# A change to a kernel

A Trainium2 kernel in raw Bass. Each change is traced through the code before it is run; then its result is given, and at the end why.

## The inputs

From the reference program:

~~~python
kernel_name = 'mk_recurrent_d2_jaxref_r8_695a0a'
~~~

The reference program's inputs, by name, type and shape:

~~~text
L0_attn_x: float32 [8, 512, 128]
L0_attn_Wq: float32 [128, 128]
L0_attn_Wk: float32 [128, 128]
L0_attn_Wv: float32 [128, 128]
L0_attn_Wo: float32 [128, 128]
L0_attn_bo: float32 [128]
L0_attn_gamma: float32 [128]
L0_attn_beta: float32 [128]
L0_ffn_router_w: float32 [8, 128]
L0_ffn_w1: float32 [8, 512, 128]
L0_ffn_b1: float32 [8, 512]
L0_ffn_w2: float32 [8, 128, 512]
L0_ffn_b2: float32 [8, 128]
L1_attn_Wqkv: float32 [384, 128]
L1_attn_bqkv: float32 [384]
L1_attn_Wd: float32 [128, 128]
L1_attn_bd: float32 [128]
L1_ffn_w_g: float32 [128, 8]
L1_ffn_c_fc: float32 [8, 128, 512]
L1_ffn_c_proj: float32 [8, 512, 128]
~~~

## The kernel

This version passes the check below. Parts that the changes do not touch are left out, as marked.

~~~python
from contextlib import ExitStack
from itertools import count
import concourse.bass as bass
import numpy as np
from concourse import mybir
P = 128
B, L, D = 8, 512, 128
T = B * L
NT = T // P
LT = L // P
E, H = 8, 512
HC = H // P
NH = 16
HD = D // NH
BH = B * NH
CAP = 1280
GROUP = 4
OWN = 8
PRODS = 4
RING = 32
# ... lines 21 to 25 left out
ROWS = len(K_PARTS) * HD
PAD = P // 2 - ROWS
EPS = 1e-5
BIG = -2.0 ** 100
F32 = mybir.dt.float32
# ... lines 31 to 39 stand in the diff
        self.eng, self.sem, self.n = eng, sem, 0
    def __call__(self, ins):
        self.n += 1
        ins.then_inc(self.sem, 1)
        self.eng.wait_ge(self.sem, self.n)
def tensors(nc, ctx):
    sems, stage = [], next(STAGES)
    def sb(name, shape, dt=F32):
        return ctx.enter_context(nc.sbuf_tensor(name, shape, dt))
    def sem(name):
        sems.append(nc.alloc_semaphore(f"{name}_{stage}"))
        return sems[-1]
    def clear():
        if sems:
            nc.clear_and_free_semaphores(sems)
# ... lines 55 to 61 stand in the diff
        stats = sb(name + "stats", [P, NT, 6])
        mv = sb(name + "mv", [P, NT, 2])
        rstd = sb(name + "rstd", [P, NT])
        x_in = [sem(f"{name}x_in{g}") for g in range(B)]
        dve_done, xn_ready = sem(name + "dve_done"), sem(name + "xn_ready")
# ... lines 67 to 72 stand in the diff
                for g in range(B):
                    sp.dma_start(x[:, g * G:(g + 1) * G, :],
                                 x_dram[g].rearrange("(t p) d -> p t d", p=P)).then_inc(x_in[g], 16)
            if loads:
                loads(sp)
        @block.vector
        def _(dve):
            link = Chain(dve, dve_done)
            def statistics(g):
                s = slice(g * G, (g + 1) * G)
                if x_dram is not None:
                    dve.wait_ge(x_in[g], 16)
# ... lines 85 to 90 left out
                nc.vector.tensor_scalar(rstd[:, s], mv[:, s, 1], EPS, None, ALU.add).then_inc(var_ready, 1)
            def scale(g):
                dve.wait_ge(std_ready, g + 1)
                s = slice(g * G, (g + 1) * G)
                link(nc.vector.reciprocal(rstd[:, s], rstd[:, s]))
                for t in range(g * G, (g + 1) * G):
                    last = nc.vector.tensor_scalar(xn[:, t, :], x[:, t, :], mv[:, t, 0:1], rstd[:, t:t + 1],
                                                   ALU.subtract, ALU.mult)
                last.then_inc(xn_ready, 1)
# ... lines 100 to 105 left out
        def _(pe):
# ... lines 107 to 110 left out
            for g in range(B):
# ... lines 112 to 116 left out
                last.then_inc(turned, 1)
# ... lines 118 to 121 left out
        def _(act):
            def root(g):
                act.wait_ge(var_ready, g + 1)
                nc.scalar.activation(rstd[:, g * G:(g + 1) * G], rstd[:, g * G:(g + 1) * G], ACT.Sqrt).then_inc(std_ready, 1)
            root(0)
            for g in range(B):
                if g + 1 < B:
# ... lines 129 to 135 stand in the diff
        eq, eqT = sb("eq", [P, LT, P]), sb("eqT", [P, L])
        v = sb("v", [P, LT, P])
        ctxT, cw = sb("ctxT", [P, P]), sb("cw", [P, P])
        neg_kmax, ksum, rk = sb("neg_kmax", [P, 1]), sb("ksum", [P, 2]), sb("rk", [P, 1])
# ... lines 140 to 142 left out
        k_exp, q_exp, v_copy = sem("k_exp"), sem("q_exp"), sem("v_copy")
        k_turned, q_turned, k_copied, q_copied = sem("k_turned"), sem("q_turned"), sem("k_copied"), sem("q_copied")
        ctx_mm, ctx_copied, cw_mm, cw_copied = sem("ctx_mm"), sem("ctx_copied"), sem("cw_mm"), sem("cw_copied")
        var_ready, std_ready = sem("yvar_ready"), sem("ystd_ready")
# ... lines 147 to 152 stand in the diff
                if b >= 1:
                    pe.wait_ge(k_exp, b)
                nc.tensor.matmul(ps_k[:, :], wk[:, :], xnT[:, b * L:(b + 1) * L], start=True, stop=True).then_inc(k_mm, 1)
                if b >= 1:
# ... lines 157 to 163 left out
            pe.wait_ge(w_in, 16 * 7)
# ... lines 165 to 206 left out
        def _(act):
            for b in range(B):
# ... lines 209 to 227 left out
                for t in range(LT):
                    last = nc.scalar.activation(eq[:, t, :], ps_qv[t // 2][:, (t % 2) * 256:(t % 2) * 256 + P], ACT.Exp,
                                                bias=neg_qmax[:, t:t + 1], accum_out=qsum[:, b % 2, t:t + 1])
# ... lines 231 to 238 left out
        def _(dve):
            link = Chain(dve, dve_done)
# ... lines 241 to 262 left out
            for b in range(B):
# ... lines 264 to 274 left out
                nc.vector.tensor_scalar(cw[:, :], ps_c[:, P:2 * P], rk[:, 0:1], float(D) ** -0.5, ALU.mult,
                                        ALU.mult).then_inc(cw_copied, 1)
# ... lines 277 to 286 left out
                link(nc.vector.tensor_tensor(y, y, row(0), ALU.add))
                for t in range(LT):
                    last = nc.vector.bn_stats(stats[:, t, :], y[:, t, :])
                link(last)
                for t in range(LT):
                    last = nc.vector.bn_aggr(mv[:, b * LT + t, :], stats[:, t, :])
                link(last)
# ... lines 294 to 311 stand in the diff
        logit = sb(name + "logit", [P, NT, E])
        top = sb(name + "top", [P, NT, 8])
        idx = sb(name + "idx", [P, NT, 8], U32)
        idxf = sb(name + "idxf", [P, 2, NT])
        oh = sb(name + "oh", [P, 2, E, NT])
        wt = sb(name + "wt", [P, 2, NT])
        gap = sb(name + "gap", [P, NT])
        cw2 = sb(name + "cw2", [P, E, NT])
        cwT = sb(name + "cwT", [P, 2, P])
        totals = sb(name + "totals", [P, 2, E, NT])
        before = sb(name + "before", [P, 2, E, NT])
        oh_ready = sem(name + "oh_ready")
        gap_ready, gap_exp, dve_done = sem(name + "gap_ready"), sem(name + "gap_exp"), sem(name + "dve_done")
        ranks_mm, cw_ready, cw_turned = sem(name + "ranks_mm"), sem(name + "cw_ready"), sem(name + "cw_turned")
        cw_copied, cw_out = sem(name + "cw_copied"), sem(name + "cw_out")
        block = ctx.enter_context(nc.Block())
        iota8, ones, upper, ident = const["iota8"], const["ones"], const["upper"], const["ident"]
        @block.sync
        def _(sp):
            if loads:
                loads(sp)
            if cwT_dram is not None:
                sp.wait_ge(cw_copied, 1)
                for h in range(2):
                    sp.dma_start(cwT_dram.rearrange("(h e) (t p) -> h (e t) p", h=2, p=P)[h],
                                 cwT[:, h, :]).then_inc(cw_out, 16)
                sp.wait_ge(cw_out, 32)
        @block.tensor
        def _(pe):
            if capacity:
                pe.wait_ge(oh_ready, 1)
                ohf = oh[:, :, :, :].rearrange("p k e t -> p (k e t)")
# ... lines 344 to 352 left out
        def _(act):
            act.wait_ge(gap_ready, 1)
            nc.scalar.activation(gap[:, :], gap[:, :], ACT.Exp).then_inc(gap_exp, 1)
        @block.vector
        def _(dve):
            link = Chain(dve, dve_done)
# ... lines 359 to 370 left out
            last.then_inc(oh_ready, 1)
            dve.wait_ge(oh_ready, 1)
            dve.wait_ge(gap_exp, 1)
# ... lines 374 to 376 left out
            if capacity:
                flat = "p k e t -> p (k e t)"
                dve.wait_ge(ranks_mm, 1)
# ... lines 380 to 387 left out
                link(nc.vector.tensor_tensor(before[:, :, :, :].rearrange(flat), before[:, :, :, :].rearrange(flat), bank[1][:, :], ALU.add))
                link(nc.vector.scalar_tensor_tensor(out=oh[:, :, :, :].rearrange(flat), in0=before[:, :, :, :].rearrange(flat),
                                                    scalar=float(capacity), in1=oh[:, :, :, :].rearrange(flat),
                                                    op0=ALU.is_lt, op1=ALU.mult))
            link(nc.vector.tensor_tensor(cw2[:, :, :], oh[:, 0, :, :], wt[:, 0:1, :].broadcast_to([P, E, NT]), ALU.mult))
            link(nc.vector.tensor_tensor(cw[:, :, :], oh[:, 1, :, :], wt[:, 1:2, :].broadcast_to([P, E, NT]), ALU.mult))
            nc.vector.tensor_tensor(cw[:, :, :], cw[:, :, :], cw2[:, :, :], ALU.add).then_inc(cw_ready, 1)
# ... lines 395 to 518 stand in the diff
        self.nc, self.xnT, self.acc, self.cw, self.h = nc, xnT, acc, cw, hidden
        self.w1_dram, self.w2_dram = w1_dram, w2_dram
        self.up_banks, self.down_bank = up_banks, down_bank
        self.w1 = [sb(f"step_w1_{i}", [P, H]) for i in range(2)]
        self.w2 = [sb(f"step_w2_{i}", [P, HC, D]) for i in range(2)]
        self.term = sb("step_term", [P, 2, LT, D])
        self.w_in = [sem(f"step_w_in{i}") for i in range(2)]
        self.up_mm, self.gelu_done, self.down_mm = sem("step_up_mm"), sem("step_gelu"), sem("step_down_mm")
        self.term_done, self.acc_done = sem("step_term"), sem("step_acc")
    def load_expert(self, sp, e):
        if e >= 2:
            sp.wait_ge(self.down_mm, (e - 1) * self.NC)
        sp.dma_start(self.w1[e % 2][:, :], self.w1_dram[e]).then_inc(self.w_in[e % 2], 16)
        sp.dma_start(self.w2[e % 2][:, :, :], self.w2_dram[e].rearrange("(c p) d -> p c d", p=P)).then_inc(self.w_in[e % 2], 16)
    def up(self, pe, k):
        e, c = divmod(k, self.NC)
        pe.wait_ge(self.w_in[e % 2], 32 * (e // 2 + 1))
        for hc in range(HC):
            if k >= 1:
                pe.wait_ge(self.gelu_done, (k - 1) * HC + hc + 1)
            self.nc.tensor.matmul(self.up_banks[hc][:, :], self.w1[e % 2][:, hc * P:(hc + 1) * P],
                                  self.xnT[:, c * L:(c + 1) * L], start=True, stop=True).then_inc(self.up_mm, 1)
    def down(self, pe, k):
        e = k // self.NC
        pe.wait_ge(self.gelu_done, (k + 1) * HC)
        if k >= 1:
            pe.wait_ge(self.term_done, k)
# ... lines 546 to 550 left out
    def gelu(self, act, k):
        if k >= 2:
            act.wait_ge(self.down_mm, k - 1)
        for hc in range(HC):
            act.wait_ge(self.up_mm, k * HC + hc + 1)
            self.nc.scalar.activation(self.h[k % 2][:, hc, :], self.up_banks[hc][:, :], ACT.Gelu).then_inc(self.gelu_done, 1)
    def weigh(self, act, k):
# ... lines 558 to 566 left out
    def add(self, pool, k):
# ... lines 568 to 575 left out
def combine(nc, name, x, s, acc, out, out_dram, stored, wait, ident, bank):
    with ExitStack() as ctx:
        sb, sem = tensors(nc, ctx)
        g = sb(name + "g", [P, 2, LT, P])
        turned, silu_done, prod_done, done = sem(name + "turned"), sem(name + "silu"), sem(name + "prod"), sem(name + "done")
        block = ctx.enter_context(nc.Block())
        @block.tensor
        def _(pe):
            for b in range(B if ident is not None else 0):
                if b >= 2:
                    pe.wait_ge(silu_done, b - 1)
                for t in range(LT):
                    last = nc.tensor.transpose(bank[b % 2][:, t * P:(t + 1) * P],
                                               acc[:, (b * LT + t) * P:(b * LT + t + 1) * P], ident[:, :])
                last.then_inc(turned, 1)
# ... lines 591 to 602 left out
        def _(dve):
            for b in range(B):
                ts = slice(b * LT, (b + 1) * LT)
                dve.wait_ge(silu_done, b + 1)
                nc.vector.tensor_tensor(g[:, b % 2, :, :], g[:, b % 2, :, :], s[:, ts, :], ALU.mult).then_inc(prod_done, 1)
                dve.wait_ge(prod_done, b + 1)
                nc.vector.tensor_tensor(out[:, ts, :], g[:, b % 2, :, :], x[:, ts, :], ALU.add).then_inc(done, 1)
        @block.sync
        def _(sp):
            for b in range(B):
                sp.wait_ge(done, b + 1)
                sp.dma_start(out_dram[b].rearrange("(t p) d -> p t d", p=P),
                             out[:, b * LT:(b + 1) * LT, :]).then_inc(stored, 16)
            if wait:
                sp.wait_ge(stored, 16 * B)
def project_qkv(nc, xnT, wT, wsT, bias, rot, w_in, bank, k_stack, q_stack, vT_dram):
    with ExitStack() as ctx:
        sb, sem = tensors(nc, ctx)
        part = sb("rot_part", [P, 2, L])
# ... lines 622 to 631 left out
        block = ctx.enter_context(nc.Block())
        @block.gpsimd
        def _(pool):
            nc.gpsimd.memset(pad[:, :], 1.0).then_inc(ones_set, 1)
# ... lines 636 to 715 left out
    bank, big, ident = w["bank"], w["big"], w["ident"]
    with ExitStack() as ctx:
        sb, sem = tensors(nc, ctx)
# ... lines 719 to 732 left out
        prod = sb("prod", [P, PRODS, P])
# ... lines 734 to 740 left out
        steps = ExpertSteps(nc, sb, sem, xnT, acc, w["L1_ffn_c_fc"], w["L1_ffn_c_proj"], w["cw"], hidden,
                            bank[3:7], bank[7])
        with nc.Block() as block:
            @block.sync
            def _(sp):
                sp.dma_start(Rb[:, 0:2, :], w["masks"]).then_inc(c_in, 16)
                for i in range(2):
                    steps.load_expert(sp, i)
            @block.vector
            def _(dve):
                nc.vector.tensor_copy(identb[:, :], ident[:, :])
                nc.vector.memset(Qmax[1][:, :, :], 0.0)
                dve.wait_ge(c_in, 16)
                nc.vector.tensor_copy(masks[:, :, :], Rb[:, 0:2, :])
            @block.gpsimd
            def _(pool):
                nc.gpsimd.memset(Qmax[0][:, :, :], 0.0)
        for I in range(-1, LT):
# ... lines 759 to 765 left out
            def _(pe):
                turn_rows(nc, A, LT - 1, ident, bank[0:2], rows_turned)
            @block.scalar
            def _(act):
                keep_rows(nc, act, Apos, LT - 1, bank[0:2], rows_turned, rows_kept)
# ... lines 771 to 773 left out
    scale = float(HD) ** -0.5
# ... lines 775 to 778 left out
        sb, sem = tensors(nc, ctx)
# ... lines 780 to 787 left out
        block = ctx.enter_context(nc.Block())
# ... lines 789 to 794 left out
            def _(pool):
                for i in range(2):
                    nc.gpsimd.memset(Qexp[i][:, :, :], 0.0)
                nc.gpsimd.memset(Apos[:, :], 1.0)
                nc.gpsimd.memset(one[:, :], 0.0).then_inc(one_cleared, 1)
                pool.wait_ge(one_cleared, 1)
                nc.gpsimd.memset(one[:, HD:HD + 1], 1.0)
# ... lines 802 to 964 left out
        last = nc.tensor.transpose(banks[d // 4][:, (d % 4) * P:(d % 4 + 1) * P], A[:, d, I * P:(I + 1) * P], ident[:, :])
# ... lines 966 to 968 left out
    rows = Apos[:, I * BH * (HD + 1):(I + 1) * BH * (HD + 1)].rearrange("p (b d) -> p d b", d=HD + 1)
# ... lines 970 to 974 left out
def solve_block(nc, I, Ed, Rb, rZ, Pn, prod, A, ident, bank, steps):
    per = steps.NC * E // LT
# ... lines 977 to 980 left out
    with ExitStack() as ctx:
        sb, sem = tensors(nc, ctx)
# ... lines 983 to 985 left out
        block = ctx.enter_context(nc.Block())
        t0 = I * P
        @block.sync
        def _(sp):
            if I:
                for i in range(2):
                    steps.load_expert(sp, 2 * I + i)
        @block.tensor
        def _(pe):
            def turn(g):
                if g >= 2:
                    pe.wait_ge(probs_in, (g - 1) * GROUP)
                keys = -(-(g + 1) * GROUP // 32) * 32
                for i in range(GROUP):
                    last = nc.tensor.transpose(bank[g % 2][:, i * P:i * P + keys], Ed[0:keys, :, g * GROUP + i],
                                               ident[0:keys, 0:keys])
                last.then_inc(probs_turned, 1)
# ... lines 1003 to 1010 left out
        def _(act):
            def copy(g):
                act.wait_ge(probs_turned, g + 1)
                if (g + 1) * GROUP > RING:
                    act.wait_ge(row_done, HD * ((g + 1) * GROUP - RING - 1))
                for i in range(GROUP):
                    r = g * GROUP + i
                    nc.scalar.activation(Pn[:, r % RING, 0:r + 1], bank[g % 2][:, i * P:i * P + r + 1], ACT.Copy,
                                         scale=rZ[:, r:r + 1]).then_inc(probs_in, 1)
# ... lines 1020 to 1028 left out
        def _(pool):
            def own_terms(g):
                ts = slice(t0 + g * OWN, t0 + (g + 1) * OWN)
                first = g * OWN % RING
# ... lines 1033 to 1066 left out
def project_out(nc, x, x_dram, s, w, Apos):
    bank, ident = w["bank"], w["ident"]
    with ExitStack() as ctx:
        sb, sem = tensors(nc, ctx)
        wdT, bd, aT = sb("wdT", [P, D]), sb("bd", [P, D]), sb("aT", [P, T])
        rows = sb("rows_b", [P, 2, LT, P])
        x_in, w_in, picked = sem("x_in"), sem("wd_in"), sem("picked")
        turned, copied, mm, read = sem("a_turned"), sem("a_copied"), sem("wd_mm"), sem("wd_read")
        block = ctx.enter_context(nc.Block())
        @block.sync
        def _(sp):
            sp.dma_start(wdT[:, :], w["wdT"]).then_inc(w_in, 16)
            sp.dma_start(bd[:, :], w["bd"].rearrange("(a d) -> a d", a=1).broadcast_to([P, D])).then_inc(w_in, 16)
            sp.dma_start(x[:, :, :].rearrange("p (b t) d -> p b t d", b=B),
                         x_dram.rearrange("b (t p) d -> p b t d", p=P)).then_inc(x_in, 16)
            sp.wait_ge(x_in, 16)
# ... lines 1083 to 1093 left out
        def _(pe):
# ... lines 1095 to 1102 left out
            pe.wait_ge(w_in, 32)
            for b in range(B):
# ... lines 1105 to 1109 left out
                last.then_inc(turned, 1)
# ... lines 1111 to 1114 left out
        def _(act):
            for b in range(B):
                act.wait_ge(turned, b + 1)
                nc.scalar.copy(aT[:, b * L:(b + 1) * L], bank[2 + b % 2][:, :]).then_inc(copied, 1)
        @block.vector
        def _(dve):
            dve.wait_ge(w_in, 32)
            for b in range(B):
                dve.wait_ge(mm, b + 1)
                nc.vector.tensor_tensor(s[:, b * LT:(b + 1) * LT, :], bank[b % 2][:, :].rearrange("p (t d) -> p t d", t=LT),
                                        bd[:, :].rearrange("p (a d) -> p a d", a=1).broadcast_to([P, LT, D]),
                                        ALU.add).then_inc(read, 1)
def program(nc, w, cst, out):
    with ExitStack() as ctx:
# ... lines 1129 to 1136 stand in the diff
            @block.sync
            def _(sp):
                for n, t in const.items():
                    sp.dma_start(t[:, :], cst[n]).then_inc(c_in, 16)
                for t, n in zip(wg, ("L0_rwT", "L1_ffn_w_g")):
                    sp.dma_start(t[:, :], w[n]).then_inc(c_in, 16)
                sp.wait_ge(c_in, 16 * (len(const) + 2))
        ident = const["ident"]
        xnT, cw = sb("xnT", [P, T]), sb("gate_cw", [P, E, NT])
        x_dram = nc.dram_tensor("x_dram", (B, L, D), F32).ap()
        vT_dram = nc.dram_tensor("vT_dram", (P, T), F32).ap()
        k_stack = nc.dram_tensor("k_stack", (B, 2, ROWS + PAD, NSLOT, L), BF16).ap()
        q_stack = nc.dram_tensor("q_stack", (B, 2, ROWS, NSLOT, L), BF16).ap()
        max_dram = nc.dram_tensor("max_dram", (B, 2, NSLOT, 3, P), BF16).ap()
        sum_dram = nc.dram_tensor("sum_dram", (B, LT, P, P), F32).ap()
        more = {**w, **cst, "bank": bank, "big": big, "ident": ident, "cw": cw}
# ... lines 1153 to 1163 stand in the diff
                        sp.dma_start(dst, w["L0_attn_" + n]).then_inc(w_in, 16)
# ... lines 1165 to 1176 stand in the diff
        acc = ctx.enter_context(nc.sbuf_tensor("acc1", [P, NT, D], F32))
        Apos = ctx.enter_context(nc.sbuf_tensor("Apos", [P, (LT * BH) * (HD + 1) + 32], F32))
        with ExitStack() as layer:
            sb, _ = tensors(nc, layer)
            A = sb("A", [P, HD, L])
            with ExitStack() as part:
                sb, sem = tensors(nc, part)
                wT, wsT = sb("wqkvT", [P, 3 * D]), sb("wswapT", [P, 2 * D])
                bias = sb("qkv_bias", [P, 5])
                rot = sb("rot", [P, 2, L])
                w_in = sem("qkv_w_in")
                def qkv_weights(sp):
                    for dst, n in ((wT[:, :], "wqkvT"), (wsT[:, :], "wswapT"), (bias[:, :], "qkv_bias"), (rot[:, :, :], "rot")):
                        sp.dma_start(dst, more[n]).then_inc(w_in, 16)
# ... lines 1191 to 1193 left out
        with ExitStack() as layer:
            sb, sem = tensors(nc, layer)
# ... lines 1196 to 1199 left out
def _layouts(a):
# ... lines 1201 to 1208 left out
    order = np.arange(D).reshape(NSLOT, 2, HD).transpose(1, 2, 0)
    swap = order[:, [1, 0, *range(2, HD)]].ravel()
    order = order.ravel()
    wq, wk, wv = a["L1_attn_Wqkv"].reshape(3, D, D)
# ... lines 1213 to 1219 left out
def _constants():
# ... lines 1221 to 1224 left out
    rot[:, 0, :, 1], rot[:, 1, :, 1] = -np.sin(t), np.sin(t)
    later = np.where(i[None, :] > i[:, None], BIG, 0.0)
    return {
        "rot": rot.reshape(P, 2, L),
        "masks": np.stack([later, later.T], axis=1).astype(np.float32),
        "ident": np.eye(P, dtype=np.float32),
# ... lines 1231 to 1236 stand in the diff
    from concourse import mybir as _mybir
    from concourse.bass_utils import run_bass_kernel_spmd as _run
    nc = _bacc.Bacc("TRN2", target_bir_lowering=False, num_devices=1)
    arrays = {}
# ... lines 1241 to 1248 left out
    cst = dram(_constants())
# ... lines 1250 to 1253 left out
~~~

## The check

Each version is built for the chip and then run in the instruction-level simulator with its race detector on. The run must end, and the outputs must be finite and agree with the reference within bounds. A version can fail by a data race, a semaphore race, a deadlock, NaN or inf, wrong values, a read of memory that it has not written, or a refusal by the build. The simulator fills memory that was never written with NaN and refuses most reads of bytes that still belong to an earlier tile.

## Change 1, to the kernel above

~~~diff
--- before.py
+++ after.py
@@ -31,9 +31,14 @@
 BF16 = mybir.dt.bfloat16
 F32R = mybir.dt.float32r
 U32 = mybir.dt.uint32
+I32 = mybir.dt.int32
 ALU = mybir.AluOpType
 ACT = mybir.ActivationFunctionType
 AX_X = mybir.AxisListType.X
+TS = 256
+NTL = (2 * T + E * (TS - 1)) // TS
+ROW = 132
+STEPS = T // TS
 STAGES = count()
 class Chain:
     def __init__(self, eng, sem):
@@ -55,7 +60,7 @@
             nc.all_engine_barrier()
     ctx.callback(clear)
     return sb, sem
-def normalise(nc, name, x_dram, x, xn, xnT, wg, ident, bank, loads=None):
+def normalise(nc, name, x_dram, x, xn, xnT, wg, ident, bank, loads=None, prepare=None):
     G = LT
     with ExitStack() as ctx:
         sb, sem = tensors(nc, ctx)
@@ -67,6 +72,10 @@
         turned, copied = sem(name + "turned"), sem(name + "copied")
         var_ready, std_ready = sem(name + "var_ready"), sem(name + "std_ready")
         block = ctx.enter_context(nc.Block())
+        if prepare:
+            @block.gpsimd
+            def _(pool):
+                prepare(pool)
         @block.sync
         def _(sp):
             if x_dram is not None:
@@ -129,7 +138,7 @@
                     root(g + 1)
                 act.wait_ge(turned, g + 1)
                 nc.scalar.copy(xnT[:, g * L:(g + 1) * L], bank[g % 2][:, :]).then_inc(copied, 1)
-def linear_attention(nc, xn, xnT, s, rows, mv, rstd, wk, wqv, wo, w_in, ident, bank):
+def linear_attention(nc, xn, xnT, s, rows, mv, rstd, wk, wqv, wo, w_in, ident, bank, send):
     with ExitStack() as ctx:
         sb, sem = tensors(nc, ctx)
         ek, ekT = sb("ek", [P, L]), sb("ekT", [P, LT, P])
@@ -147,6 +156,9 @@
         out_mm, out_read, dve_done = sem("out_mm"), sem("out_read"), sem("attn_dve_done")
         block = ctx.enter_context(nc.Block())
         ps_k, ps_qv, ps_kT, ps_qT, ps_c, ps_o = bank[0], (bank[1], bank[2]), bank[3], bank[4], bank[5], bank[6]
+        @block.gpsimd
+        def _(pool):
+            send(pool)
         @block.tensor
         def _(pe):
             def project(b):
@@ -294,18 +306,103 @@
             nc.vector.tensor_scalar(rstd[:, :], mv[:, :, 1], EPS, None, ALU.add).then_inc(var_ready, 1)
             dve.wait_ge(std_ready, 1)
             link(nc.vector.reciprocal(rstd[:, :], rstd[:, :]))
-def finish_layernorm(nc, pool, done, part, b, s, rows, mv, rstd):
-    if part == 0:
-        if b:
-            pool.wait_ge(done, b)
-        for t in range(b * LT, (b + 1) * LT):
-            last = nc.gpsimd.tensor_scalar(s[:, t, :], s[:, t, :], mv[:, t, 0:1], rstd[:, t:t + 1], ALU.subtract, ALU.mult)
-        last.then_inc(done, 1)
-    else:
-        y = s[:, b * LT:(b + 1) * LT, :]
-        for n, op in ((0, ALU.mult), (1, ALU.add)):
-            pool.wait_ge(done, B + 2 * b + n)
-            nc.gpsimd.tensor_tensor(y, y, rows[:, n + 1:n + 2, :].broadcast_to([P, LT, D]), op).then_inc(done, 1)
+def route(nc, name, rows, slot, wt, eid, const, bank):
+    with ExitStack() as ctx:
+        sb, sem = tensors(nc, ctx)
+        logit = sb(name + "logit", [P, NT, E])
+        top = sb(name + "top", [P, NT, 8])
+        idx = sb(name + "idx", [P, NT, 8], U32)
+        idxf = sb(name + "idxf", [P, 2, NT])
+        oh = sb(name + "oh", [P, 2, E, NT])
+        gap = sb(name + "gap", [P, NT])
+        totals = sb(name + "totals", [P, 2, E, NT])
+        place = sb(name + "place", [P, 2, E, NT])
+        more = sb(name + "more", [P, E, STEPS])
+        tiles, last_tile, first = sb(name + "tiles", [P, E]), sb(name + "last_tile", [P, E]), sb(name + "first", [P, E])
+        past = sb(name + "past", [P, NTL, E])
+        slotf, eidf = sb(name + "slotf", [P, 2, NT]), sb(name + "eidf", [P, NTL])
+        oh_ready, ranks_mm = sem(name + "oh_ready"), sem(name + "ranks_mm")
+        gap_ready, gap_exp, dve_done = sem(name + "gap_ready"), sem(name + "gap_exp"), sem(name + "dve_done")
+        block = ctx.enter_context(nc.Block())
+        iota8, ones, upper = const["iota8"], const["ones"], const["upper"]
+        steps, tile_no = const["steps"], const["tile_no"]
+        @block.gpsimd
+        def _(pool):
+            for k in range(2):
+                nc.gpsimd.memset(rows[k][:, :, D + 1:ROW], 0.0)
+                nc.gpsimd.iota(rows[k][:, :, D:D + 1].bitcast(I32).rearrange("p t a -> p (t a)"), [[P, NT]], base=k * T,
+                               channel_multiplier=1)
+        @block.tensor
+        def _(pe):
+            pe.wait_ge(oh_ready, 1)
+            ohf = oh[:, :, :, :].rearrange("p k e t -> p (k e t)")
+            nc.tensor.matmul(bank[1][:, :], upper[:, :], ohf, start=True, stop=True)
+            nc.tensor.matmul(bank[2][:, :], ones[:, :], ohf, start=True, stop=True).then_inc(ranks_mm, 1)
+        @block.scalar
+        def _(act):
+            act.wait_ge(gap_ready, 1)
+            nc.scalar.activation(gap[:, :], gap[:, :], ACT.Exp).then_inc(gap_exp, 1)
+            for h in range(2):
+                ts = slice(h * NT // 2, (h + 1) * NT // 2)
+                nc.scalar.copy(rows[1][:, ts, 0:D], rows[0][:, ts, 0:D])
+        @block.vector
+        def _(dve):
+            link = Chain(dve, dve_done)
+            link(nc.vector.tensor_copy(logit[:, :, :].rearrange("p t e -> p (t e)"), bank[7][:, 0:NT * E]))
+            for t in range(NT):
+                last = nc.vector.max(top[:, t, :], logit[:, t, :])
+            link(last)
+            for t in range(NT):
+                last = nc.vector.max_index(idx[:, t, :], top[:, t, :], logit[:, t, :])
+            link(last)
+            nc.vector.tensor_tensor(gap[:, :], top[:, :, 1], top[:, :, 0], ALU.subtract).then_inc(gap_ready, 1)
+            link(nc.vector.tensor_copy(idxf[:, :, :], idx[:, :, 0:2].rearrange("p t k -> p k t")))
+            for k in range(2):
+                last = nc.vector.tensor_tensor(oh[:, k, :, :], iota8[:, :].rearrange("p (e a) -> p e a", a=1).broadcast_to([P, E, NT]),
+                                               idxf[:, k:k + 1, :].broadcast_to([P, E, NT]), ALU.is_equal)
+            last.then_inc(oh_ready, 1)
+            dve.wait_ge(oh_ready, 1)
+            dve.wait_ge(gap_exp, 1)
+            link(nc.vector.tensor_scalar(wt[:, 1, :], gap[:, :], 1.0, None, ALU.add))
+            link(nc.vector.reciprocal(wt[:, 0, :], wt[:, 1, :]))
+            link(nc.vector.tensor_tensor(wt[:, 1, :], gap[:, :], wt[:, 0, :], ALU.mult))
+            flat = "p k e t -> p (k e t)"
+            dve.wait_ge(ranks_mm, 1)
+            link(nc.vector.tensor_copy(totals[:, :, :, :].rearrange(flat), bank[2][:, :]))
+            for k in range(2):
+                for e in range(E):
+                    last = nc.vector.tensor_tensor_scan(place[:, k, e, :], ones[:, 0:NT], totals[:, k, e, :],
+                                                        0.0 if k == 0 else place[:, 0, e, NT - 1:NT],
+                                                        ALU.mult, ALU.add)
+                link(last)
+            link(nc.vector.tensor_tensor(more[:, :, :], steps[:, :].rearrange("p (a j) -> p a j", a=1).broadcast_to([P, E, STEPS]),
+                                         place[:, 1, :, NT - 1:NT].broadcast_to([P, E, STEPS]), ALU.is_lt))
+            link(nc.vector.tensor_reduce(tiles[:, :], more[:, :, :], AX_X, ALU.add))
+            link(nc.vector.tensor_tensor_scan(last_tile[:, :], ones[:, 0:E], tiles[:, :], 0.0, ALU.mult, ALU.add))
+            link(nc.vector.tensor_tensor(first[:, :], last_tile[:, :], tiles[:, :], ALU.subtract))
+            link(nc.vector.tensor_scalar(first[:, :], first[:, :], float(TS), None, ALU.mult))
+            link(nc.vector.tensor_tensor(past[:, :, :], tile_no[:, :].rearrange("p (j a) -> p j a", a=1).broadcast_to([P, NTL, E]),
+                                         last_tile[:, :].rearrange("p (a e) -> p a e", a=1).broadcast_to([P, NTL, E]), ALU.is_ge))
+            link(nc.vector.tensor_reduce(eidf[:, :], past[:, :, :], AX_X, ALU.add))
+            link(nc.vector.tensor_scalar(eid[:, :], eidf[:, :], float(E - 1), None, ALU.min))
+            link(nc.vector.tensor_tensor(place[:, :, :, :], place[:, :, :, :], totals[:, :, :, :], ALU.subtract))
+            link(nc.vector.tensor_tensor(place[:, :, :, :].rearrange(flat), place[:, :, :, :].rearrange(flat), bank[1][:, :], ALU.add))
+            for k in range(2):
+                last = nc.vector.tensor_tensor(place[:, k, :, :], place[:, k, :, :],
+                                               first[:, :].rearrange("p (e a) -> p e a", a=1).broadcast_to([P, E, NT]), ALU.add)
+            link(last)
+            link(nc.vector.tensor_tensor(place[:, :, :, :].rearrange(flat), place[:, :, :, :].rearrange(flat), oh[:, :, :, :].rearrange(flat), ALU.mult))
+            for k in range(2):
+                last = nc.vector.tensor_reduce(slotf[:, k, :], place[:, k, :, :].rearrange("p e t -> p t e"), AX_X, ALU.add)
+            link(last)
+            link(nc.vector.tensor_copy(slot[:, :, :], slotf[:, :, :]))
+def send_rows(nc, pool, rows, slot, rows_dram, rows_set, sent):
+    pool.wait_ge(rows_set, 16)
+    for k in range(2):
+        for t in range(NT):
+            nc.gpsimd.indirect_dma_start(rows_dram, bass.IndirectOffsetOnAxis(slot[:, k, t:t + 1], 0),
+                                         rows[k][:, t, :], None).then_inc(sent, 16)
+    pool.wait_ge(sent, 16 * 2 * NT)
 def gate(nc, name, capacity, cw, cwT_dram, const, bank, loads=None):
     with ExitStack() as ctx:
         sb, sem = tensors(nc, ctx)
@@ -395,124 +492,184 @@
             if cwT_dram is not None:
                 dve.wait_ge(cw_turned, 1)
                 nc.vector.tensor_copy(cwT[:, :, :].rearrange("p h q -> p (h q)"), bank[3][:, 0:2 * P]).then_inc(cw_copied, 1)
-def experts(nc, name, xnT, acc, w1_dram, w2_dram, b1_dram, b2_dram, cwT_dram, bank, finish):
-    NC = T // L
-    K = E * NC
+def routed_experts(nc, name, eid, rows_dram, o_dram, w1_dram, w2_dram, b1_dram, b2_dram, ident, bank, big, finish):
+    NB, NO = 3, 4
+    s, lrows, mv, rstd = finish
     with ExitStack() as ctx:
         sb, sem = tensors(nc, ctx)
-        w1 = [sb(f"{name}w1_{i}", [P, H]) for i in range(2)]
-        w2 = [sb(f"{name}w2_{i}", [P, HC, D]) for i in range(2)]
-        b1 = [sb(f"{name}b1_{i}", [P, HC]) for i in range(2)]
-        cwb = [sb(f"{name}cwb_{i}", [P, T]) for i in range(2)]
-        b2, cwT = sb(name + "b2", [E, D]), sb(name + "cwT", [E, T])
-        h = [sb(f"{name}h{i}", [P, HC, L]) for i in range(2)]
-        term = sb(name + "term", [P, 2, L])
-        w_in, aux_in = [sem(f"{name}w_in{i}") for i in range(2)], [sem(f"{name}aux_in{i}") for i in range(2)]
-        b2_in, up_mm, gelu_done = sem(name + "b2_in"), sem(name + "up_mm"), sem(name + "gelu_done")
-        down_mm, term_done, acc_done = sem(name + "down_mm"), sem(name + "term_done"), sem(name + "acc_done")
-        bias_mm, acc_set, finished = sem(name + "bias_mm"), sem(name + "acc_set"), sem(name + "finished")
+        w1 = [sb(f"{name}w1_{i}", [P, H]) for i in range(NB)]
+        w2 = [sb(f"{name}w2_{i}", [P, HC, D]) for i in range(NB)]
+        b1 = [sb(f"{name}b1_{i}", [P, HC]) for i in range(NB)]
+        b2 = [sb(f"{name}b2_{i}", [P, D]) for i in range(NB)]
+        xt = [sb(f"{name}xt_{i}", [P, 2, ROW]) for i in range(NB)]
+        xT = [sb(f"{name}xT_{i}", [P, TS]) for i in range(2)]
+        h = [sb(f"{name}h_{i}", [P, HC, TS]) for i in range(2)]
+        o = [sb(f"{name}o_{i}", [P, 2, D]) for i in range(NO)]
+        to = [sb(f"{name}to_{i}", [P, 2], U32) for i in range(NO)]
+        x_in = [sem(f"{name}x_in{i}") for i in range(NB)]
+        w_in = [sem(f"{name}w_in{i}") for i in range(NB)]
+        turned, xT_done, to_done = sem(name + "turned"), sem(name + "xT_done"), sem(name + "to_done")
+        up_mm, gelu_done, down_mm, o_done = sem(name + "up_mm"), sem(name + "gelu"), sem(name + "down_mm"), sem(name + "o_done")
+        o_out = [sem(f"{name}o_out{i}") for i in range(NO)]
+        finished = sem(name + "finished")
         block = ctx.enter_context(nc.Block())
         @block.sync
         def _(sp):
-            def load_w(e):
-                i = e % 2
-                if e >= 2:
-                    sp.wait_ge(down_mm, (e - 1) * NC)
-                sp.dma_start(w1[i][:, :], w1_dram[e]).then_inc(w_in[i], 16)
-                sp.dma_start(w2[i][:, :, :], w2_dram[e].rearrange("(c p) d -> p c d", p=P)).then_inc(w_in[i], 16)
-            def load_aux(e):
-                i = e % 2
-                if e >= 2:
-                    sp.wait_ge(term_done, (e - 1) * NC)
-                sp.dma_start(b1[i][:, :], b1_dram[e]).then_inc(aux_in[i], 16)
-                sp.dma_start(cwb[i][:, :], cwT_dram[e:e + 1, :].broadcast_to([P, T])).then_inc(aux_in[i], 16)
-            load_w(0)
-            sp.dma_start(b2[:, :], b2_dram).then_inc(b2_in, 16)
-            sp.dma_start(cwT[:, :], cwT_dram).then_inc(b2_in, 16)
-            load_aux(0)
-            load_w(1)
-            load_aux(1)
-            for e in range(2, E):
-                load_w(e)
-                load_aux(e)
+            for i in range(NTL):
+                n = i % NB
+                if i >= NB:
+                    sp.wait_ge(to_done, i - NB + 1)
+                    sp.wait_ge(turned, i - NB + 1)
+                sp.dma_start(xt[n][:, :, :], rows_dram[i * TS:(i + 1) * TS].rearrange("(j p) c -> p j c", p=P)).then_inc(x_in[n], 16)
+                e = sp.value_load(eid[0:1, i:i + 1], min_val=0, max_val=E - 1)
+                if i >= NB:
+                    sp.wait_ge(o_done, i - NB + 1)
+                sp.dma_start(w1[n][:, :], w1_dram[bass.ds(e, 1)].rearrange("a d h -> (a d) h")).then_inc(w_in[n], 16)
+                sp.dma_start(b1[n][:, :], b1_dram[bass.ds(e, 1)].rearrange("a p c -> (a p) c")).then_inc(w_in[n], 16)
+                sp.dma_start(w2[n][:, :, :], w2_dram[bass.ds(e, 1)].rearrange("a (c p) d -> p (a c) d", p=P)).then_inc(w_in[n], 16)
+                sp.dma_start(b2[n][:, :], b2_dram[bass.ds(e, 1), :].broadcast_to([P, D])).then_inc(w_in[n], 16)
         @block.tensor
         def _(pe):
-            def bias(c):
-                if c >= 2:
-                    pe.wait_ge(acc_set, c - 1)
-                nc.tensor.matmul(bank[6 + c % 2][:, :], b2[:, :], cwT[:, c * L:(c + 1) * L],
-                                 start=True, stop=True).then_inc(bias_mm, 1)
-            def up(k):
-                e, c = divmod(k, NC)
-                if c == 0:
-                    pe.wait_ge(w_in[e % 2], 32 * (e // 2 + 1))
+            def turn(i):
+                pe.wait_ge(x_in[i % NB], 16 * (i // NB + 1))
+                if i >= 2:
+                    pe.wait_ge(xT_done, i - 1)
+                for j in range(2):
+                    last = nc.tensor.transpose(bank[i % 2][:, j * P:(j + 1) * P], xt[i % NB][:, j, 0:D], ident[:, :])
+                last.then_inc(turned, 1)
+            def up(i):
+                pe.wait_ge(w_in[i % NB], 64 * (i // NB + 1))
+                pe.wait_ge(xT_done, i + 1)
+                if i >= 2:
+                    pe.wait_ge(gelu_done, HC * (i - 1))
                 for hc in range(HC):
-                    if k:
-                        pe.wait_ge(gelu_done, (k - 1) * HC + hc + 1)
-                    nc.tensor.matmul(bank[hc][:, :], w1[e % 2][:, hc * P:(hc + 1) * P], xnT[:, c * L:(c + 1) * L],
+                    nc.tensor.matmul(big[1 + i % 2][:, hc * TS:(hc + 1) * TS], w1[i % NB][:, hc * P:(hc + 1) * P], xT[i % 2][:, :],
                                      start=True, stop=True).then_inc(up_mm, 1)
-            def down(k):
-                e = k // NC
-                pe.wait_ge(gelu_done, (k + 1) * HC)
-                if k >= 2:
-                    pe.wait_ge(term_done, k - 1)
-                for hc in range(HC):
-                    last = nc.tensor.matmul(bank[4 + k % 2][:, :], w2[e % 2][:, hc, :], h[k % 2][:, hc, :],
-                                            start=(hc == 0), stop=(hc == HC - 1))
+            def down(i):
+                pe.wait_ge(gelu_done, HC * (i + 1))
+                if i >= 2:
+                    pe.wait_ge(o_done, i - 1)
+                for j in range(2):
+                    for hc in range(HC):
+                        last = nc.tensor.matmul(bank[6 + i % 2][:, j * D:(j + 1) * D], h[i % 2][:, hc, j * P:(j + 1) * P],
+                                                w2[i % NB][:, hc, :], start=(hc == 0), stop=(hc == HC - 1))
                 last.then_inc(down_mm, 1)
-            pe.wait_ge(b2_in, 32)
-            for k in range(K):
-                up(k)
-                if k < NC:
-                    bias(k)
-                if k:
-                    down(k - 1)
-            down(K - 1)
+            turn(0)
+            for i in range(NTL):
+                up(i)
+                if i + 1 < NTL:
+                    turn(i + 1)
+                if i:
+                    down(i - 1)
+            down(NTL - 1)
         @block.scalar
         def _(act):
-            for k in range(K):
-                e, c = divmod(k, NC)
-                if c == 0:
-                    act.wait_ge(aux_in[e % 2], 32 * (e // 2 + 1))
-                if k >= 2:
-                    act.wait_ge(down_mm, k - 1)
+            for i in range(NTL):
+                act.wait_ge(w_in[i % NB], 64 * (i // NB + 1))
+                if i >= 2:
+                    act.wait_ge(down_mm, i - 1)
                 for hc in range(HC):
-                    act.wait_ge(up_mm, k * HC + hc + 1)
-                    nc.scalar.activation(h[k % 2][:, hc, :], bank[hc][:, :], ACT.Gelu,
-                                         bias=b1[e % 2][:, hc:hc + 1]).then_inc(gelu_done, 1)
+                    act.wait_ge(up_mm, HC * i + 2 * (hc // 2) + 2)
+                    nc.scalar.activation(h[i % 2][:, hc, :], big[1 + i % 2][:, hc * TS:(hc + 1) * TS], ACT.Gelu,
+                                         bias=b1[i % NB][:, hc:hc + 1]).then_inc(gelu_done, 1)
         @block.gpsimd
         def _(pool):
-            for k in range(K):
-                e, c = divmod(k, NC)
-                if k < NC:
-                    pool.wait_ge(acc_set, k + 1)
-                pool.wait_ge(term_done, k + 1)
-                if k:
-                    pool.wait_ge(acc_done, k)
-                out = acc[:, c * L:(c + 1) * L]
-                nc.gpsimd.tensor_tensor(out, out, term[:, k % 2, :], ALU.add).then_inc(acc_done, 1)
-                if e < 2:
-                    finish_layernorm(nc, pool, finished, e, c, *finish)
+            for i in range(NTL):
+                pool.wait_ge(o_done, i + 1)
+                pool.wait_ge(to_done, i + 1)
+                for j in range(2):
+                    nc.gpsimd.indirect_dma_start(o_dram, bass.IndirectOffsetOnAxis(to[i % NO][:, j:j + 1], 0),
+                                                 o[i % NO][:, j, :], None).then_inc(o_out[i % NO], 16)
+            for n in range(NO):
+                pool.wait_ge(o_out[n], 32 * len(range(n, NTL, NO)))
         @block.vector
         def _(dve):
-            def keep_bias(c):
-                dve.wait_ge(bias_mm, c + 1)
-                nc.vector.tensor_copy(acc[:, c * L:(c + 1) * L], bank[6 + c % 2][:, :]).then_inc(acc_set, 1)
-            def weigh(k):
-                e, c = divmod(k, NC)
-                if c == 0:
-                    dve.wait_ge(aux_in[e % 2], 32 * (e // 2 + 1))
-                if k >= 2:
-                    dve.wait_ge(acc_done, k - 1)
-                dve.wait_ge(down_mm, k + 1)
-                nc.vector.tensor_tensor(term[:, k % 2, :], bank[4 + k % 2][:, :], cwb[e % 2][:, c * L:(c + 1) * L],
-                                        ALU.mult).then_inc(term_done, 1)
-            keep_bias(0)
-            keep_bias(1)
-            for k in range(K):
-                if k + 2 < NC:
-                    keep_bias(k + 2)
-                weigh(k)
+            link = Chain(dve, finished)
+            def take(i):
+                dve.wait_ge(turned, i + 1)
+                if i >= 2:
+                    dve.wait_ge(up_mm, HC * (i - 1))
+                nc.vector.tensor_copy(xT[i % 2][:, :], bank[i % 2][:, 0:TS]).then_inc(xT_done, 1)
+                if i >= NO:
+                    dve.wait_ge(o_out[i % NO], 32 * (i // NO))
+                nc.vector.tensor_copy(to[i % NO][:, :], xt[i % NB][:, :, D:D + 1].bitcast(U32).rearrange("p j a -> p (j a)")).then_inc(to_done, 1)
+            def give(i):
+                dve.wait_ge(w_in[i % NB], 64 * (i // NB + 1))
+                dve.wait_ge(down_mm, i + 1)
+                nc.vector.tensor_tensor(o[i % NO][:, :, :], bank[6 + i % 2][:, 0:2 * D].rearrange("p (j d) -> p j d", j=2),
+                                        b2[i % NB][:, :].rearrange("p (a d) -> p a d", a=1).broadcast_to([P, 2, D]),
+                                        ALU.add).then_inc(o_done, 1)
+            def finish_batch(b):
+                for t in range(b * LT, (b + 1) * LT):
+                    last = nc.vector.tensor_scalar(s[:, t, :], s[:, t, :], mv[:, t, 0:1], rstd[:, t:t + 1], ALU.subtract, ALU.mult)
+                link(last)
+                y = s[:, b * LT:(b + 1) * LT, :]
+                for n, op in ((1, ALU.mult), (2, ALU.add)):
+                    link(nc.vector.tensor_tensor(y, y, lrows[:, n:n + 1, :].broadcast_to([P, LT, D]), op))
+            take(0)
+            for i in range(NTL):
+                if i + 1 < NTL:
+                    take(i + 1)
+                if i:
+                    give(i - 1)
+                if 2 <= i < 2 + B:
+                    finish_batch(i - 2)
+            give(NTL - 1)
+def combine_rows(nc, name, x, s, wt, o_dram, out_dram, stored, wait):
+    with ExitStack() as ctx:
+        sb, sem = tensors(nc, ctx)
+        r = [sb(f"{name}r{k}", [P, NT, D]) for k in range(2)]
+        g = sb(name + "g", [P, 2, LT, D])
+        r_in = [sem(f"{name}r_in{b}") for b in range(B)]
+        scaled, summed, silu_done, prod_done, done = (sem(name + "scaled"), sem(name + "summed"), sem(name + "silu"),
+                                                      sem(name + "prod"), sem(name + "done"))
+        block = ctx.enter_context(nc.Block())
+        @block.sync
+        def _(sp):
+            for b in range(B):
+                for k in range(2):
+                    sp.dma_start(r[k][:, b * LT:(b + 1) * LT, :],
+                                 o_dram[k * T + b * L:k * T + (b + 1) * L].rearrange("(t p) d -> p t d", p=P)).then_inc(r_in[b], 16)
+            for b in range(B):
+                sp.wait_ge(done, b + 1)
+                sp.dma_start(out_dram[b].rearrange("(t p) d -> p t d", p=P),
+                             x[:, b * LT:(b + 1) * LT, :]).then_inc(stored, 16)
+            if wait:
+                sp.wait_ge(stored, 16 * B)
+        @block.vector
+        def _(dve):
+            def mix(b):
+                dve.wait_ge(scaled, b + 1)
+                for t in range(b * LT, (b + 1) * LT):
+                    last = nc.vector.scalar_tensor_tensor(out=r[1][:, t, :], in0=r[1][:, t, :], scalar=wt[:, 1, t:t + 1], in1=r[0][:, t, :],
+                                                          op0=ALU.mult, op1=ALU.add)
+                last.then_inc(summed, 1)
+            def close(b):
+                ts = slice(b * LT, (b + 1) * LT)
+                dve.wait_ge(silu_done, b + 1)
+                nc.vector.tensor_tensor(g[:, b % 2, :, :], g[:, b % 2, :, :], s[:, ts, :], ALU.mult).then_inc(prod_done, 1)
+                dve.wait_ge(prod_done, b + 1)
+                nc.vector.tensor_tensor(x[:, ts, :], g[:, b % 2, :, :], x[:, ts, :], ALU.add).then_inc(done, 1)
+            mix(0)
+            for b in range(B):
+                if b + 1 < B:
+                    mix(b + 1)
+                close(b)
+        @block.scalar
+        def _(act):
+            def scale(b):
+                act.wait_ge(r_in[b], 32)
+                for t in range(b * LT, (b + 1) * LT):
+                    last = nc.scalar.activation(r[0][:, t, :], r[0][:, t, :], ACT.Copy, scale=wt[:, 0, t:t + 1])
+                last.then_inc(scaled, 1)
+            scale(0)
+            for b in range(B):
+                if b + 1 < B:
+                    scale(b + 1)
+                act.wait_ge(summed, b + 1)
+                if b >= 2:
+                    act.wait_ge(done, b - 1)
+                nc.scalar.activation(g[:, b % 2, :, :], r[1][:, b * LT:(b + 1) * LT, :], ACT.Silu).then_inc(silu_done, 1)
 class ExpertSteps:
     NC = T // L
     def __init__(self, nc, sb, sem, xnT, acc, w1_dram, w2_dram, cw, hidden, up_banks, down_bank):
@@ -1129,8 +1286,9 @@
         sb, sem = tensors(nc, ctx)
         big = [ctx.enter_context(nc.psum_tensor(f"banks{i}", [P, 1024], F32)) for i in range(4)]
         bank = [big[i // 2][:, (i % 2) * 512:(i % 2 + 1) * 512] for i in range(8)]
-        cwT_dram = nc.dram_tensor("cwT_dram", (E, T), F32).ap()
-        const = {n: sb(n + "_c", list(cst[n].shape)) for n in ("ident", "upper", "ones", "iota8")}
+        rows_dram = nc.dram_tensor("rows_dram", (NTL * TS, ROW), F32).ap()
+        o_dram = nc.dram_tensor("o_dram", (2 * T + P, D), F32).ap()
+        const = {n: sb(n + "_c", list(cst[n].shape)) for n in ("ident", "upper", "ones", "iota8", "steps", "tile_no")}
         wg = [sb(f"wg{i}", [P, E]) for i in range(2)]
         c_in = sem("const_in")
         with nc.Block() as block:
@@ -1153,11 +1311,15 @@
         with ExitStack() as layer:
             sb, sem = tensors(nc, layer)
             x_stored = sem("x_stored")
-            x, s, acc = sb("x", [P, NT, D]), sb("s", [P, NT, D]), sb("acc", [P, T])
+            x, s = sb("x", [P, NT, D]), sb("s", [P, NT, D])
+            slot, wt, eid = sb("slot", [P, 2, NT], U32), sb("wt", [P, 2, NT]), sb("eid", [P, NTL], U32)
+            blank = sb("blank", [P, ROW])
+            rows_set, blank_set, sent = sem("rows_set"), sem("blank_set"), sem("sent")
             rows, mv, rstd = sb("rows", [P, 3, D]), sb("ymv", [P, NT, 2]), sb("yrstd", [P, NT])
             with ExitStack() as part:
                 sb, sem = tensors(nc, part)
-                xn = sb("xn", [P, NT, D])
+                xr = [sb(f"xr{k}", [P, NT, ROW]) for k in range(2)]
+                xn = xr[0][:, :, 0:D]
                 wk, wqv, wo, w_in = sb("wk", [P, D]), sb("wqv", [P, 2, D]), sb("wo", [P, D]), sem("attn_w_in")
                 def attention_weights(sp):
                     for dst, n in ((wk[:, :], "Wk"), (wqv[:, 0, :], "Wq"), (wqv[:, 1, :], "Wv"), (wo[:, :], "Wo")):
@@ -1165,12 +1327,20 @@
                     for i, n in enumerate(("bo", "gamma", "beta")):
                         sp.dma_start(rows[:, i, :],
                                      w["L0_attn_" + n].rearrange("(a d) -> a d", a=1).broadcast_to([P, D])).then_inc(w_in, 16)
-                normalise(nc, "n0_", w["L0_attn_x"], x, xn, xnT, wg[0], ident, bank, attention_weights)
-                linear_attention(nc, xn, xnT, s, rows, mv, rstd, wk, wqv, wo, w_in, ident, bank)
-            gate(nc, "g0_", None, cw, cwT_dram, const, bank)
-            experts(nc, "e0_", xnT, acc, w["L0_w1T"], w["L0_w2T"], w["L0_b1T"], w["L0_ffn_b2"], cwT_dram, bank,
-                    (s, rows, mv, rstd))
-            combine(nc, "c0_", x, s, acc, x, x_dram, x_stored, False, ident, bank)
+                    sp.wait_ge(blank_set, 2)
+                    sp.dma_start(rows_dram.rearrange("(n p) c -> p n c", p=P),
+                                 blank[:, :].rearrange("p (a c) -> p a c", a=1).broadcast_to([P, NTL * TS // P, ROW])).then_inc(rows_set, 16)
+                def blank_rows(pool):
+                    nc.gpsimd.memset(blank[:, :], 0.0).then_inc(blank_set, 1)
+                    pool.wait_ge(blank_set, 1)
+                    nc.gpsimd.iota(blank[:, D:D + 1].bitcast(I32), [[0, 1]], base=2 * T, channel_multiplier=1).then_inc(blank_set, 1)
+                normalise(nc, "n0_", w["L0_attn_x"], x, xn, xnT, wg[0], ident, bank, attention_weights, blank_rows)
+                route(nc, "g0_", xr, slot, wt, eid, const, bank)
+                linear_attention(nc, xn, xnT, s, rows, mv, rstd, wk, wqv, wo, w_in, ident, bank,
+                                 lambda pool: send_rows(nc, pool, xr, slot, rows_dram, rows_set, sent))
+            routed_experts(nc, "e0_", eid, rows_dram, o_dram, w["L0_w1T"], w["L0_w2T"], w["L0_b1T"], w["L0_ffn_b2"],
+                           ident, bank, big, (s, rows, mv, rstd))
+            combine_rows(nc, "c0_", x, s, wt, o_dram, x_dram, x_stored, False)
             sb, _ = tensors(nc, layer)
             normalise(nc, "n1_", None, x, sb("xn1", [P, NT, D]), xnT, wg[1], ident, bank,
                       lambda sp: sp.wait_ge(x_stored, 16 * B))
@@ -1231,6 +1401,8 @@
         "upper": (i[:, None] < i[None, :]).astype(np.float32),
         "ones": np.ones((P, P), np.float32),
         "iota8": np.tile(np.arange(8, dtype=np.float32), (P, 1)),
+        "steps": np.tile(np.arange(STEPS, dtype=np.float32) * TS, (P, 1)),
+        "tile_no": np.tile(np.arange(NTL, dtype=np.float32), (P, 1)),
     }
 def kernel(**inputs):
     import concourse.bacc as _bacc
~~~

### Trace

1. Hunks in order.
- Constants: `TS`=256, `NTL`=(8192+2040)//256=39, `ROW`=132, `STEPS`=16.
- `normalise`: optional gpsimd `prepare`. `linear_attention`: gpsimd `send`.
- `finish_layernorm` removed. `route` added: banks 1, 2, 7; writes `slot`, `wt`, `eid`, the tail columns of `xr` and all of `xr[1]`. `send_rows` added: 64 scatters into `rows_dram`.
- `experts` replaced by `routed_experts`: 39 tiles of 256 rows, banks 0-7, scatters into `o_dram`. `combine_rows` added: `r`, `g`, `x`.
- `program`: new DRAM tensors, `blank`, `xr`, `xn` as a slice of `xr[0]`, `route` before attention. Constants `steps` and `tile_no`.

2. Blank rows. The pool memsets `blank` (blank_set=1), waits 1, then iota writes column 128 (blank_set=2). SP waits 2, then writes `rows_dram`. 39·256/128=78 blocks, so every one of the 9984 rows is written. Row n·128+p holds index 8192+p, and `o_dram` has 8192+128 rows, so the largest index is 8319, in bounds. `send_rows` begins with `pool.wait_ge(rows_set, 16)`; one DMA feeds that semaphore, so a real row cannot be overtaken by its blank.

3. `xr` contents. `xn` covers columns 0:128 of `xr[0]`. Memset covers 129:132 and iota 128:129, disjoint. Iota gives k·4096+128t+p, which matches the `(t p)` layout. ACT copies t 0..15 and 16..31 into `xr[1]`. All 132 columns of both tiles are therefore written before the block ends. Is the iota write in `route` racing the ACT copy? The columns differ. During attention the pool reads `xr`; the printed attention lines write `s`, not `xn`, and its other uses of `xn` are left out.

4. Does moving `route` disturb PSUM? It reads `bank[7]` first, as the logits of `normalise` (their writer is in left-out lines), then PE writes banks 1 and 2. Attention's list is banks 0 to 6 and starts in a later block. Two matmuls precede one `ranks_mm` increment; TensorE completes matmuls in order, as the Trainium skill's TensorE page says, so the last increment covers both.

5. Route arithmetic. `oh` is [P,2,8,32], 512 columns, one bank. Scan k=0 starts at 0, k=1 at `place[:,0,e,31]`, with a `link` between. The final entry is the expert's count, at most 4096 as a token's two experts differ. j·256<count for j 0..15 gives ceil(count/256); count 4096 gives 16. The inclusive sum is `last_tile`, exclusive times 256 is `first`. `past` counts experts finished by tile j; unused tiles give 8, clipped to 7. Subtracting totals makes the scan exclusive, `bank[1]` adds the count of lower partitions, since `upper` is i<j. Maximum tile sum: floor(10232/256)=39, so slots stay below 9984.

6. Same-engine dependencies on DVE in `route`: each dependent step passes through `link`. `gap` goes out by `gap_ready` and back by `gap_exp`; `oh` is awaited by `oh_ready`. Loops issue independent slices and link the last; the DVE queue is FIFO. `wt` becomes 1/(1+g) and g/(1+g). Both tensor inputs sit in partition quadrant 0.

7. `send_rows`: destinations are distinct, each (token, k) having one slot, so no duplicate lies within or across those 64 DMAs. Final wait is 16·64=1024, the exact total. `xr` is released only after that.

8. SP in `routed_experts`. Tiles 0-2 need no waits. i=3: `to_done`≥1, `turned`≥1, so both readers of `xt[0]` are done; weights wait `o_done`≥1. `o_done` for tile 0 follows down 0, Gelu 0 and the `b2` read, so all weight readers are past. i=38: n=2, o_done≥36. `x_in[2]` and `w_in[2]` end at 13·16=208 and 13·64=832; the last waits want 16·13 and 64·13. Can a later load satisfy an earlier wait? No: its issue depends on the earlier tile's completion chain through those waits.

9. PE and DVE by hand. turn(0) writes bank 0; take(0) sets xT_done=1; up(0) writes banks 2,3. turn(1) uses bank 1; up(1) banks 4,5; down(0) bank 6. turn(2) needs xT_done≥1. up(2) needs gelu_done≥4, clearing banks 2,3. down(2) needs o_done≥1, clearing bank 6. take(2) needs up_mm≥4 before rewriting `xT[0]`. Gelu(2) needs down_mm≥1 before rewriting `h[0]`. ACT hc=0 waits up_mm 4i+2, hc=2 waits 4i+4, so PE has left a bank before ACT reads it. The second `start` in bank 6 (j=1) comes after j=0's group is complete; only bits are cleared, not data.

10. Deadlock? DVE trip i runs take(i+1), give(i-1). take(4) at i=3 waits `o_out[0]`≥32, needing give(0), done at i=1. SP weights for tile 3 need give(0), whose down(0) follows turn(2) in PE trip 1; turn(2)'s load was issued without a weight wait. Middle trip i=20: weights 20 need o_done≥18, give(17) in DVE trip 18, down(17) in PE trip 18 after turn(19), loaded earlier by SP. No cycle. The tail ends with down(38), give(38).

11. `to` and `o` reuse: take(i) waits 32·(i//4), both scatters of tile i-4, and give(i) follows on the same queue. Uint32 copying of these indices is exact. The pool waits both o_done and to_done.

12. Scatters into `o_dram`. Real rows are unique. Padding rows target 8192+p, unique inside one DMA. Across DMAs they repeat: an unused tile's j=0 and j=1 both write rows 8192..8319, and no wait lies between them. DMA completion is unordered per the DMA page. Is it harmful? `combine_rows` reads only k·4096+..., up to row 8191, so those bytes are never consumed. Values cannot go wrong; only a detector that tracks scattered DRAM rows and leaves DMAs of one queue unordered would object. The printed lines do not settle this.

13. `finish_batch` replaces pool waits with `link`; trips 2..9 cover b 0..7 with distinct slices of `s`, all before `combine_rows`. The removed `acc_set`/`term_done` waits go with removed buffers.

14. `combine_rows`: r_in[b]≥32 covers both loads; mix(b) waits `scaled`, which carries the `r[1]` load too. Silu waits `summed` and, from b=2, done≥b-1, freeing `g[b%2]`. close waits `silu_done`, then `prod_done`. Trip order: ACT scale(b+1) before silu(b), DVE mix(b+1) before close(b); no cycle. `x` slices are written before their store and awaited in the next `normalise` by `x_stored`.

15. Legality. GpSimd touches no PSUM. `sp.value_load` reads a finished `eid`, bounded 0..7. Expert buffers add about 32 KiB where larger [P,T] tiles vanished; `xr` adds 33 KiB but shares its scope with modest attention buffers. The semaphore count is 18 for the expert stage.

16. Weighing: values, waits and bounds close. The riskiest new access is the repeated trash-row scatter; its effect is confined because `o_dram[k * T + b * L:...]` never reads it. A pass is expected, with a DRAM race report as the main alternative.

Verdict before the run: it passes the check (chance of passing: 67 in 100).

### Result

The version failed with a data race.

~~~text
RaceCondition: Single-core race (core 0)
WRITE(o_dram) without proper synchronization with prior op WRITE(o_dram) that updates e0_o_out0_6 to 144, but this WRITE only waited on e0_o_out0_6 >= 128 since its last clear or decrement (16 increments before that are not counted). Both are SDMA packets (numbered per (queue, engine) ring, over the whole run, in the order their producers registered them): prior is packet #96 on SWDGE queue 0 (qPoolDynamic) engine 0; current is packet #97 on SWDGE queue 0 (qPoolDynamic) engine 0: same ring (engine 0), but no packet from #96 up to (not including) #97 carries DMB or WB, and a bit on the later pa [cut]
Prior Instruction I-4016 :  PL DMACopy out=[dt.float32@o_dram_set:[[128, 8320], [1, 128]]] in=[dt.float32@e0_o_0_set:[[256, 128], [1, 128]], dt.uint32@e0_to_0_set:[[2, 128], [1, 1]], R[Pool_last_index_4014]] queue=qPoolDynamic mode=Copy oob_is_err=True cce_op=AluOpType.bypass single_packet=False ant_dge_precooked=False  update:S[e0_o_out0_6]+=16
Current Instruction I-4019 :  PL DMACopy out=[dt.float32@o_dram_set:[[128, 8320], [1, 128]]] in=[dt.float32@e0_o_0_set+128:[[256, 128], [1, 128]], dt.uint32@e0_to_0_set+1:[[2, 128], [1, 1]], R[Pool_last_index_4017]] queue=qPoolDynamic mode=Copy oob_is_err=True cce_op=AluOpType.bypass single_packet=False ant_dge_precooked=False  update:S[e0_o_out0_6]+=16
~~~

## Trying a fix

Step 12 found this fault. I-4016 (`j`=0) raises e0_o_out0_6 to 144; I-4019 (`j`=1) waited only for 128. Both are tile 16's scatters into `o_dram`. Every blank block holds the same index 8192+p; each blank row needs its own target. The message is cut after "later pa".

~~~diff
--- before.py
+++ after.py
@@ -398,5 +398,5 @@
             link(nc.vector.tensor_copy(slot[:, :, :], slotf[:, :, :]))
 def send_rows(nc, pool, rows, slot, rows_dram, rows_set, sent):
-    pool.wait_ge(rows_set, 16)
+    pool.wait_ge(rows_set, 32)
     for k in range(2):
         for t in range(NT):
@@ -1288,5 +1288,5 @@
         bank = [big[i // 2][:, (i % 2) * 512:(i % 2 + 1) * 512] for i in range(8)]
         rows_dram = nc.dram_tensor("rows_dram", (NTL * TS, ROW), F32).ap()
-        o_dram = nc.dram_tensor("o_dram", (2 * T + P, D), F32).ap()
+        o_dram = nc.dram_tensor("o_dram", (2 * T + NTL * TS, D), F32).ap()
         const = {n: sb(n + "_c", list(cst[n].shape)) for n in ("ident", "upper", "ones", "iota8", "steps", "tile_no")}
         wg = [sb(f"wg{i}", [P, E]) for i in range(2)]
@@ -1314,5 +1314,5 @@
             x, s = sb("x", [P, NT, D]), sb("s", [P, NT, D])
             slot, wt, eid = sb("slot", [P, 2, NT], U32), sb("wt", [P, 2, NT]), sb("eid", [P, NTL], U32)
-            blank = sb("blank", [P, ROW])
+            blank, tail = sb("blank", [P, D]), sb("blank_tail", [P, NTL * TS // P, ROW - D])
             rows_set, blank_set, sent = sem("rows_set"), sem("blank_set"), sem("sent")
             rows, mv, rstd = sb("rows", [P, 3, D]), sb("ymv", [P, NT, 2]), sb("yrstd", [P, NT])
@@ -1328,11 +1328,13 @@
                         sp.dma_start(rows[:, i, :],
                                      w["L0_attn_" + n].rearrange("(a d) -> a d", a=1).broadcast_to([P, D])).then_inc(w_in, 16)
-                    sp.wait_ge(blank_set, 2)
-                    sp.dma_start(rows_dram.rearrange("(n p) c -> p n c", p=P),
-                                 blank[:, :].rearrange("p (a c) -> p a c", a=1).broadcast_to([P, NTL * TS // P, ROW])).then_inc(rows_set, 16)
+                    sp.wait_ge(blank_set, 3)
+                    sp.dma_start(rows_dram.rearrange("(n p) c -> p n c", p=P)[:, :, 0:D],
+                                 blank[:, :].rearrange("p (a c) -> p a c", a=1).broadcast_to([P, NTL * TS // P, D])).then_inc(rows_set, 16)
+                    sp.dma_start(rows_dram.rearrange("(n p) c -> p n c", p=P)[:, :, D:ROW], tail[:, :, :]).then_inc(rows_set, 16)
                 def blank_rows(pool):
                     nc.gpsimd.memset(blank[:, :], 0.0).then_inc(blank_set, 1)
-                    pool.wait_ge(blank_set, 1)
-                    nc.gpsimd.iota(blank[:, D:D + 1].bitcast(I32), [[0, 1]], base=2 * T, channel_multiplier=1).then_inc(blank_set, 1)
+                    nc.gpsimd.memset(tail[:, :, 1:ROW - D], 0.0).then_inc(blank_set, 1)
+                    nc.gpsimd.iota(tail[:, :, 0:1].bitcast(I32).rearrange("p t a -> p (t a)"), [[P, NTL * TS // P]], base=2 * T,
+                                   channel_multiplier=1).then_inc(blank_set, 1)
                 normalise(nc, "n0_", w["L0_attn_x"], x, xn, xnT, wg[0], ident, bank, attention_weights, blank_rows)
                 route(nc, "g0_", xr, slot, wt, eid, const, bank)
~~~

Blank row n·128+p now targets 8192+128n+p, at most 18175 in an `o_dram` of 18176 rows, so no two scatters share a row. Three `blank_set` increments and two DMAs, 32 on `rows_set`, are counted anew. `blank_tail` takes 1248 bytes per partition against 16 saved in `blank`. The new risks are a refusal of the 16-byte runs and a later fault that the race hid; tile 0's unordered scatters drew no report, which suggests rows are told apart. Chance of passing: 83 in 100.

The patched version passed the check.

The pass confirms that distinct padding targets end the race. It was not run on a chip. The patch cures the fault: no two scatters share an `o_dram` row, and none of them gained a wait. It gives up memory, `o_dram` growing from 8320 to 18176 rows, and blanks `rows_dram` with two DMAs, one in 16-byte runs. No run tested the new count of 32 on `rows_set` alone. The printed code shows no other place to mend.

## Why change 1 failed

The deciding rule comes from the message, and the Trainium skill's DMA page agrees: one queue does not order two writes; a wait on the first one's completion semaphore does. Before the change, `pool.wait_ge(acc_done, k)` ordered the pool's adds in `acc`, and the old `experts` scattered nothing to DRAM.

Chip (not run): checker only. `combine_rows` reads rows up to 8191, so no output depends on which trash write lands.

The trace in hindsight. Step 12 described such a collision and let it go. It wrote that "no wait lies between them", cited unordered completion, then asked whether the bytes are consumed. The check fails on any data race, read or not. It then called the detector's view unsettled, though the check names a race detector and the DMA page denies order within a queue. Nothing printed exempted this write.

Step 12 also named too few tiles: "an unused tile's j=0 and j=1". That pair does collide, but it is not the reported one. At least 8192/256=32 tiles carry real rows, so tile 16 is used. A used tile repeats a trash row in its two halves only when it is an expert's last tile with fewer than 128 real rows in it. Its j=0 is part padding and its j=1 all padding. Step 12 left open neighbouring tiles under four apart too, which could share trash rows without a wait. In the patched version each padding row has its own target, so all these pairs are gone together.

Step 7's distinct slots hold. Step 16 then weighed an unordered write by its effect on values.

To carry over. When padding rows of an indirect scatter share trash destinations, check that two scatters hitting the same trash row are separated by a completion wait, or give each padding row its own destination. Rows never read still count as a race for this checker.
